# A change to a kernel

A Trainium2 kernel in raw Bass. Each change is traced through the code before it is run; then its result is given, and at the end why.

## The inputs

From the reference program:

~~~python
kernel_name = 'mk_conv_attn_hybrid_d2_conv_nchw384_r2_262ab9'
~~~

The reference program's inputs, by name, type and shape:

~~~text
x: float32 [32, 192, 32, 32]
L0_conv_w_qkv: float32 [576, 192]
L0_conv_b_qkv: float32 [576]
L0_conv_temperature: float32 [8, 1, 1]
L0_conv_w_proj: float32 [192, 192]
L0_conv_b_proj: float32 [192]
L1_attn_Wq: float32 [192, 192]
L1_attn_Wk: float32 [192, 192]
L1_attn_Wv: float32 [192, 192]
L1_ffn_W1: float32 [768, 192]
L1_ffn_b1: float32 [768]
L1_ffn_W2: float32 [192, 768]
L1_ffn_b2: float32 [192]
~~~

## The kernel

This version passes the check below. Parts that the changes do not touch are left out, as marked.

~~~python
from contextlib import ExitStack
import numpy as np
import concourse.bass as bass
from concourse import mybir
F32 = mybir.dt.float32
F16 = mybir.dt.float16
BF16 = mybir.dt.bfloat16
ALU = mybir.AluOpType
ACT = mybir.ActivationFunctionType
AX = mybir.AxisListType
RMAX = bass.bass_isa.ReduceOp.max
RADD = bass.bass_isa.ReduceOp.add
P = 128
C = 192
CH = C // 2
NTOK = 1024
TT = NTOK // P
XH = 8
XD = C // XH
NH = 6
D = C // NH
HID = 4 * C
MH = HID // P
NGROUPS = 5
LN_EPS = 1e-5
Q_EPS = 1e-5
QB = 128.0
NORM_EPS2 = 1e-24
MASKED = -1e30
WTOP = 16.0
UNITS = NH * TT
KI = UNITS // 3
GROUP = 6
TILES = [(1, 7), (3, 5), (0, 6), (2, 4)]
AHEAD = 3
PV_AT = (8, 11)
BATCH = 4
NBI = KI // BATCH
SUMS = 4
MAXES = 16
OT_AT, BACK_AT = 18, 19
RING = 4
STACKS = 8 * 16
def qtile(n):
    return TILES[n // 6 % 4][n % 2]
def triple_of(n):
    return 2 * (n // 6) + n % 2
def unit_of(k, hh):
    return 6 * (k // 2) + k % 2 + 2 * hh
def last_slot(images):
    return 12 * (NBI * images - 1) + BACK_AT
def triples_at(images, slot):
    return [k for k in range(KI * images) if 6 * (k // 2) + PV_AT[k % 2] == slot]
def batches_at(images, slot, at):
    return [j for j in range(NBI * images) if 12 * j + at == slot]
def batch_tiles(j):
    return sorted(qtile(unit_of(k, 0)) for k in range(BATCH * j, BATCH * j + BATCH))
def place(k):
    return batch_tiles(k // BATCH).index(qtile(unit_of(k, 0)))
def sum_col(n):
    k = triple_of(n)
    return 3 * (BATCH * (k // BATCH % SUMS) + place(k)) + n % 6 // 2
def transposed(images):
    out = []
    for slot in range(last_slot(images) + 1):
        m = slot - AHEAD
        if 0 <= m < UNITS * images:
            out += [(slot, "p", m, c0, min(4, qtile(m) + 1 - c0)) for c0 in range(0, qtile(m) + 1, 4)]
        out += [(slot, "o", j, 0, 0) for j in batches_at(images, slot, BACK_AT)]
    return out
CHUNKS = {images: transposed(images) for images in (2, GROUP)}
PT_IMG = len(CHUNKS[2]) // 4
assert all(len(c) == 2 * PT_IMG * images for images, c in CHUNKS.items())
STEPS = ["xt0", "xt1", "xt2", "xt3", "g0", "g1", "wg0", "wg1", "na", "rb", "u", "mt", "t0", "t1", "t2", "t3",
         "z0", "z1", "z2", "z3", "qk0", "qk1", "qk2", "qk3", "qk4", "qk5", "v0", "v1", "v2", "v3"]
FREES = {"wg0": 2, "wg1": 2, "mt": 2}
LN_PER = 26
XSOFT = 9
FRONT_STEPS = len(STEPS)
NEEDS = {"g0": "xt3", "wg0": "g1", "na": "wg1", "mt": "u", "t0": "mt", "qk0": "z3"}
def bank_of(step):
    return STEPS.index(step) % 2
def freed(step):
    i = STEPS.index(step)
    return sum(FREES.get(s, 1) for s in STEPS[i % 2:i + 1:2])
FRONT_FREES = [freed(STEPS[-2]), freed(STEPS[-1])]
assert FRONT_STEPS % 2 == 0
SLOTS = {"xt0": 0, "xt1": 1, "xt2": 2, "xt3": 4, "g0a": 5, "g0": 6, "g1a": 7, "g1": 8, "wg0": 9, "wg1": 10,
# ... lines 89 to 91 left out
SMALL_SLOTS = {"norms": 12, "rdiag": 13, "logits": 16, "xexp": 17, "attn": 17.5, "ln_stats0": 22, "ln_stats1": 25,
               "ln_norm0": 27, "ln_norm1": 28, "ln_round0": 28.5, "ln_round1": 29}
def hybrid_kernel(nc, x, wa, wb, wv, wpt, bp, temp, w3, w1, b1, w2, b2, out):
    B = x.shape[0]
    GS = B // NGROUPS
    assert GS == GROUP and B - NGROUPS * GS == 2
    ctx = ExitStack()
    with ctx:
        def sb(name, shape, dt=F32):
            return ctx.enter_context(nc.sbuf_tensor(name, shape, dt))
        def sem(name):
            return ctx.enter_context(nc.semaphore(name))
        ident = sb("ident", [P, P])
        ident16 = sb("ident16", [P, P], F16)
# ... lines 106 to 110 left out
        WT = sb("WT", [CH + 1, 2, 2 * C])
        WV = sb("WV", [CH, 2, C + 1])
        WPT = sb("WPT", [CH, 2, C])
        IADD = sb("IADD", [CH + 1, 2, C])
# ... lines 115 to 124 left out
        mrs = sb("mrs", [P, TT])
        negone = sb("negone", [P, TT])
        sc = sb("sc", [P, 64])
        X = sb("X", [CH + 1, 2, NTOK])
        XT = sb("XT", [P, TT, C + 1])
        Z = XT[:, :, 0:C]
        zt = sb("zt", [P, 3, NTOK], F16)
        small = zt[:, :, :].rearrange("p a b -> p (a b)").bitcast(F32)
        G = small[0:CH + 1, 0:2 * (C + 1)].rearrange("p (a b) -> p a b", a=2)
        TK = small[0:CH + 1, 386:386 + 2 * C].rearrange("p (a b) -> p a b", a=2)
        U = small[0:CH, 770:770 + 2 * C].rearrange("p (a b) -> p a b", a=2)
        LOG = small[0:CH, 1154:1154 + 2 * CH].rearrange("p (a b) -> p a b", a=2)
        NK = sb("NK", [CH, 4])
        RD = sb("RD", [CH, 2, CH])
        ATT = RD
        MT = sb("MT", [CH + 1, 2, C])
        hi_z = sb("hi_z", [P, 3 * NTOK], F16)
        QKH = hi_z[:, :].rearrange("p (a b) -> p a b", a=3)
        zcat = hi_z[:, :].rearrange("p (a b) -> p a b", a=TT)
        PROD = hi_z[0:CH + 1, :].bitcast(F32)[:, 0:4 * C].rearrange("p (a b) -> p a b", a=2)
        T0 = sb("T0", [P, 2, TT, C])
        QS0 = sb("QS0", [P, NH, NTOK], F16)
        KS0 = sb("KS0", [P, NH, NTOK], F16)
        V0 = sb("V0", [P, TT, C])
        odd = sb("odd", [P, GS * 3 * NTOK if GS * 3 * NTOK > 18432 else 18432], F16)
        QS1 = odd[:, 0:6144].rearrange("p (a b) -> p a b", a=NH)
        KS1 = odd[:, 6144:12288].rearrange("p (a b) -> p a b", a=NH)
        QKL = odd[:, 12288:15360].rearrange("p (a b) -> p a b", a=3)
        V1 = odd[:, 15360:18432].bitcast(F32).rearrange("p (a b) -> p a b", a=TT)
        QS, KS, V = [QS0, QS1], [KS0, KS1], [V0, V1]
        Z2 = odd[:, 0:GS * 3 * NTOK].rearrange("p (b h j n) -> p b h j n", b=GS, h=2, j=3)
        Y2 = odd[:, 0:GS * 3 * NTOK].bitcast(F32).rearrange("p (b h n) -> p b h n", b=GS, h=2)
        T1 = sb("T1", [P, GS, TT, C])
        BF = T1[:, GS - 1, 0:4, :].rearrange("p t c -> p (t c)")
        T1H = T1[:, :, :, :].rearrange("p b (h t) c -> p b h (t c)", h=2)
        work = sb("work", [P, 9216])
        PS = [work[:, 0:1024].rearrange("p (a b) -> p a b", a=2), work[:, 1024:3072].rearrange("p (a b) -> p a b", a=2)]
        PTS = [work[:, 3072:5120].rearrange("p (a b) -> p a b", a=RING),
               work[:, 5120:9216].rearrange("p (a b) -> p a b", a=RING)]
        H = work[:, 0:512 * MH].rearrange("p (m n) -> p m n", m=MH)
        HS = work[:, 512 * MH:512 * 3 * MH].bitcast(F16).rearrange("p (h s m n) -> p h s m n", h=2, s=2, m=MH)
        OS = work[0:CH, 0:4096].rearrange("p (s c n) -> p s c n", s=4, c=2)
        OT = work[:, 4096:4096 + 4 * 4 * C].rearrange("p (s n) -> p s n", s=4)
# ... lines 168 to 170 left out
        stats = sb("stats", [P, TT, 6])
        mv = sb("mv", [P, TT, 2])
        rstd = sb("rstd", [P, TT])
# ... lines 174 to 193 left out
        S = ctx.enter_context(nc.psum_tensor("S", [P, 2, 1024], F32))
        PT = [ctx.enter_context(nc.psum_tensor(f"PT{i}", [P, 512], F32)) for i in range(2)]
        OUT = ctx.enter_context(nc.psum_tensor("OUT", [P, 512], F32))
        FR = ctx.enter_context(nc.psum_tensor("FR", [P, 512], F32))
        FB = [FR[:, :], S[:, 0, 512:1024]]
        Y = [S[:, i // 2, 512 * (i % 2):512 * (i % 2) + 512] for i in range(4)]
        ZP = [FR[:, :], OUT[:, :]]
# ... lines 201 to 218 left out
        stacked = [sem(f"stacked{i}") for i in range(2)]
        scores_full = sem("scores_full")
        max_made = sem("max_made")
        exp_made = sem("exp_made")
# ... lines 223 to 225 left out
        oT_made = sem("oT_made")
        t1_step = sem("t1_step")
        ln2_step = sem("ln2_step")
        rstd2_made = sem("rstd2_made")
        z2lo_made = sem("z2lo_made")
        z2t_full = sem("z2t_full")
        z2t_made = sem("z2t_made")
        y1_full = sem("y1_full")
        z2_normed = sem("z2_normed")
        z2_rounded = sem("z2_rounded")
# ... lines 236 to 254 left out
        def groups(e, body, tail):
            with e.Fori(0, NGROUPS) as g:
                body(g)
                tail(g)
        LAST = NGROUPS
        def after(g, u, per, n):
            return g * (GS * per) + (u * per + n)
        def wait_freed(e, g, u, step, less=0):
            b = bank_of(step)
            e.wait_ge(front_free[b], after(g, u, FRONT_FREES[b], freed(step) - less))
        def fronts_at(slot, run, parts, fronts):
            for u in range(fronts):
                for name, at in parts:
                    if UNITS * u + int(at) == slot:
                        run(name, u)
        def by_act(i, chunk):
            return chunk[1] == "p" and chunk[3] > 0
        def pt_copy(eng, copy, g, images, i):
            _, _, m, c0, k = CHUNKS[images][i]
            eng.wait_ge(pt_full[i % 2], after(g, 0, PT_IMG, i // 2 + 1))
            if m >= 2 * RING:
                eng.wait_ge(pv_made, after(g, 0, KI, triple_of(m - 2 * RING) + 1))
            copy(PTS[m % 2][:, m // 2 % RING, P * c0:P * (c0 + k)], PT[i % 2][:, 0:P * k]).then_inc(pt_free[i % 2], 1)
        def chunks_at(images, slot):
            return [(i, c) for i, c in enumerate(CHUNKS[images]) if c[0] == slot]
        def alone(e):
            e.sem_inc(passed, 1)
        block = ctx.enter_context(nc.Block())
        @block.sync
        def _(sp):
# ... lines 285 to 290 left out
            def load_x(b):
                sp.dma_start(X[0:CH, :, :], x[b].rearrange("(c p) n -> p c n", p=CH)).then_inc(x_in, 16)
            def front(g, u, more):
                if more:
                    sp.wait_ge(front_full, after(g, u, FRONT_STEPS, STEPS.index("t3") + 1))
                    load_x(g * GS + (u + 1))
                sp.wait_ge(qklo_made, after(g, u, 6, 6))
                for grp in range(2):
                    for r, stack, srcs in ((grp, QS, (QKH, QKL, QKH, QKL)), (2 + grp, KS, (QKH, QKH, QKL, QKL))):
                        for part in range(4):
                            sp.dma_start(stack[u % 2][32 * part:32 * part + 32, 3 * grp:3 * grp + 3, :],
                                         srcs[part][32 * r:32 * r + 32, :, :]).then_inc(stacked[grp], 16)
            def store(b, s, n):
                hf = s % 2
                sp.wait_ge(os_made, n)
                sp.dma_start(out[b].rearrange("(c p) n -> p c n", p=CH)[:, :, 512 * hf:512 * hf + 512],
                             OS[:, s, :, :]).then_inc(stored[s], 16)
# ... lines 308 to 314 left out
            def body(g):
                for u in range(GS):
                    front(g, u + 1, True)
            def group_tail(g):
                with sp.Fori(0, GS // 2) as b2:
                    for s in range(4):
                        store(g * GS + b2 * 2 + s // 2, s, g * (2 * GS) + b2 * 4 + (s + 3))
# ... lines 322 to 328 left out
        def _(pool):
# ... lines 330 to 350 left out
            pool.affine_select(out=bm, in_=bm, compare_op=ALU.is_ge, fill=MASKED, base=XD - 1,
                               pattern=[[0, 2], [XD, CH // XD], [0, XD]], channel_multiplier=-1).then_inc(cst_made, 1)
            pool.tensor_copy(ident16[:, :], ident[:, :]).then_inc(cst_made, 1)
            pool.tensor_copy(identb[:, :], ident[:, :]).then_inc(cst_made, 1)
            pool.wait_ge(prep, 3)
# ... lines 356 to 360 left out
            def front(g, u):
                pool.wait_ge(norm2_made, after(g, u, 1, 1))
                pool.tensor_tensor(NK[:, :], NK[:, :], halfneg[0:CH, 0:4], ALU.pow).then_inc(rnorm_made, 1)
                pool.wait_ge(ln_step, after(g, u, LN_PER, 16))
                pool.tensor_tensor(rstd[:, :], mv[:, :, 1], epst[:, :], ALU.add).then_inc(rstd_made, 1)
                pool.wait_ge(rstd_made, after(g, u, 2, 1))
                pool.tensor_tensor(rstd[:, :], rstd[:, :], halfneg[:, 0:TT], ALU.pow).then_inc(rstd_made, 1)
                for hf in range(2):
                    pool.wait_ge(ln_step, after(g, u, LN_PER, 25 + hf))
                    ts = slice(4 * hf, 4 * hf + 4)
                    pool.tensor_tensor(zcat[:, ts, C:2 * C], Z[:, ts, :], zcat[:, ts, 0:C],
                                       ALU.subtract).then_inc(zlo_made, 1)
            front(0, 0)
            def body(g):
                for u in range(GS):
                    front(g, u + 1)
            def group_tail(g):
                with pool.Fori(0, GS) as b:
                    ab = pool.snap(g * GS + b)
                    pool.wait_ge(ln2_step, ab * 16 + 16)
                    pool.wait_ge(z2_normed, ab * 8 + 8)
                    pool.tensor_tensor(rstd[:, :], mv[:, :, 1], epst[:, :], ALU.add).then_inc(rstd2_made, 1)
                    pool.tensor_tensor(mrs[:, :], mv[:, :, 0], negone[:, :], ALU.mult).then_inc(rstd2_made, 1)
                    pool.wait_ge(rstd2_made, ab * 4 + 1)
                    pool.tensor_tensor(rstd[:, :], rstd[:, :], halfneg[:, 0:TT], ALU.pow).then_inc(rstd2_made, 1)
                    pool.wait_ge(rstd2_made, ab * 4 + 3)
                    pool.tensor_tensor(mrs[:, :], mrs[:, :], rstd[:, :], ALU.mult).then_inc(rstd2_made, 1)
                    for hf in range(2):
                        pool.wait_ge(z2_rounded, ab * 2 + (hf + 3))
                        ts = slice(4 * hf, 4 * hf + 4)
                        pool.tensor_tensor(zcat[:, ts, C:2 * C], Z[:, ts, :], zcat[:, ts, 0:C],
                                           ALU.subtract).then_inc(z2lo_made, 1)
                pool.wait_ge(max1_step, (g + 1) * (GS * MH + 1) + MH)
                alone(pool)
                pool.partition_all_reduce(gam1, run1, P, RMAX).then_inc(gam1_made, 1)
                pool.wait_ge(max2_step, (g + 1) * (GS * 2 + 1))
                alone(pool)
                pool.partition_all_reduce(gam2, run2, P, RMAX).then_inc(gam2_made, 1)
            groups(pool, body, group_tail)
            front(LAST, 1)
        @block.tensor
        def _(pe):
# ... lines 403 to 407 left out
            def front_part(name, g, u):
                FR = FB[bank_of({"g0a": "g0", "g1a": "g1"}.get(name, name))]
                if name not in ("g0", "g1"):
                    step = {"g0a": "g0", "g1a": "g1"}.get(name, name)
                    i = STEPS.index(step)
                    if i >= 2:
                        wait_freed(pe, g, u, STEPS[i - 2])
                    elif u:
                        wait_freed(pe, g, u - 1, STEPS[i - 2])
                    if step in NEEDS:
                        wait_freed(pe, g, u, NEEDS[step])
# ... lines 419 to 472 left out
                elif name.startswith("qk"):
                    i = int(name[2:])
                    m, hf = i // 2, i % 2
                    for j in range(3):
                        for w in (W3h, W3l):
                            last = mm(FR, w[:, j, P * m:P * m + P], zt[:, j, 512 * hf:512 * hf + 512],
                                      start=(j == 0 and w is W3h), stop=(j == 2 and w is W3l))
                else:
                    k = int(name[1:])
                    for t in range(2):
                        for j in range(3):
                            for w in (W3h, W3l):
                                last = mm(FR[:, C * t:C * t + C], zt[:, j, (2 * k + t) * P:(2 * k + t + 1) * P],
                                          w[:, j, 2 * C:3 * C], start=(j == 0 and w is W3h),
                                          stop=(j == 2 and w is W3l))
                last.then_inc(front_full, 1)
            def turn_z(bank, k):
                v = bank.bitcast(F16).rearrange("p (j n) -> p j n", j=4)
                for t in range(2):
                    for j in range(3):
                        last = tr(v[:, j, P * t:P * t + P], zcat[:, 2 * k + t, P * j:P * j + P], ident16[:, :])
                return last
            pe.sem_inc(ot_full, 4)
            pe.sem_inc(y2_full, 4)
            pe.sem_inc(z2t_full, 4)
            pe.sem_inc(z2lo_made, 2)
            for name in SLOTS:
                front_part(name, 0, 0)
            def attention(g, images, fronts):
                for n in range(last_slot(images) + 1):
                    if n < UNITS * images:
                        u, h, qt = n // UNITS, 3 * (n % UNITS // 24) + n % 6 // 2, qtile(n)
                        if n % 24 == 0:
                            pe.wait_ge(stacked[n % UNITS // 24], after(g, u, STACKS, STACKS))
                        if n >= 2:
                            pe.wait_ge(exp_made, after(g, 0, UNITS, n - 1))
                        q = QS[u % 2][:, h, P * qt:P * qt + P]
                        w = P * (qt + 1)
                        for c0 in range(0, w, 512):
                            mm(S[:, n % 2, c0:min(w, c0 + 512)], q, KS[u % 2][:, h, c0:min(w, c0 + 512)],
                               start=True, stop=c0 + 512 < w)
                        mm(S[:, n % 2, w - P:w], identb[:, :], causal[:, :], start=False,
                           stop=True).then_inc(scores_full, 1)
                    for i, (_, kind, m, c0, k) in chunks_at(images, n):
                        bank = PT[i % 2]
                        if kind == "p" and c0 == 0:
                            pe.wait_ge(exp_made, after(g, 0, UNITS, m + 1))
                        if kind == "p":
                            if i >= 2:
                                pe.wait_ge(pt_free[i % 2], after(g, 0, PT_IMG, i // 2))
                            for j in range(c0, c0 + k):
                                last = tr(bank[:, P * (j - c0):P * (j - c0) + P], PS[m % 2][:, m // 2 % 2, P * j:P * j + P],
                                          ident[:, :])
                            last.then_inc(pt_full[i % 2], 1)
                    for k in triples_at(images, n):
                        u, grp, qt = k // KI, k % KI // 8, qtile(unit_of(k, 0))
                        done = [i for i, c in enumerate(CHUNKS[images]) if c[1] == "p" and c[2] <= unit_of(k, 2)]
                        for b in range(2):
                            pe.wait_ge(pt_free[b], after(g, 0, PT_IMG, max(i for i in done if i % 2 == b) // 2 + 1))
                        if k % KI == 0:
                            for step in STEPS[-2:]:
                                wait_freed(pe, g, u, step)
                        if k and k % BATCH == 0:
                            pe.wait_ge(oT_made, after(g, 0, NBI, k // BATCH))
                        o = P * place(k)
                        for j in range(qt + 1):
                            for hh in range(3):
                                h = 3 * grp + hh
                                last = mm(OUT[32 * hh:32 * hh + 32, o:o + P],
                                          V[u % 2][:, j, D * h:D * h + D], PTS[k % 2][:, unit_of(k, hh) // 2 % RING, P * j:P * j + P],
                                          start=(j == 0), stop=(j == qt), tile_position=(0, 32 * hh))
                        last.then_inc(pv_made, 1)
                    for i, (_, kind, j, _, _) in chunks_at(images, n):
                        if kind == "o":
                            pe.wait_ge(pt_free[i % 2], after(g, 0, PT_IMG, i // 2))
                            pe.wait_ge(oT_made, after(g, 0, NBI, j + 1))
                            for q in range(BATCH):
                                last = tr(PT[i % 2][:, CH * q:CH * q + CH], oT[:, P * q:P * q + P],
                                          ident[0:CH, 0:CH])
                            last.then_inc(pt_full[i % 2], 1)
                    fronts_at(n, lambda name, u: front_part(name, g, u + 1), SLOTS.items(), fronts)
            def ffn1(rhs, bank, i):
                for j in range(3):
                    last = mm(bank, W1b[:, j, P * (i % 6):P * (i % 6) + P], rhs[:, j, :],
                              start=(j == 0), stop=(j == 2))
                return last
            def turn_out(src, hf):
                for c in range(2):
                    for t in range(4):
                        o = 512 * c + P * t
                        last = tr(S[0:CH, hf, o:o + P], src(t, c), ident[:, :])
                return last
            def body(g):
                attention(g, GS, GS)
            def group_tail(g):
                nb = g + 1
                pe.wait_ge(t1_step, nb * (GS * 3 * NBI))
                for i in range(2):
                    pe.wait_ge(front_free[i], nb * (GS * FRONT_FREES[i]) + FRONT_FREES[i])
                for st in stacked:
                    pe.wait_ge(st, nb * (GS * STACKS) + STACKS)
                alone(pe)
                def turn_z2(ab, k):
                    if k % 2 == 0:
                        pe.wait_ge(z2lo_made, ab * 2 + (k // 2 + 3))
                    if k >= 2:
                        pe.wait_ge(z2t_made, ab * 4 + (k - 1))
                    turn_z(ZP[k % 2], k).then_inc(z2t_full, 1)
                def y1(b, ab, ab1):
                    for m in range(MH):
                        if m == 0:
                            pe.wait_ge(z2t_made, ab * 4 + 4)
                            alone(pe)
                        pe.wait_ge(max1_step, ab * MH + g + (m + MH - 1))
                        alone(pe)
                        for hf in range(2):
                            bank = S[:, m % 2, 512 * hf:512 * hf + 512]
                            mm(bank, B1S[:, P * m:P * m + P], onesb[:, :].broadcast_to([P, 512]), start=True, stop=False)
                            for j in range(3):
                                last = mm(bank, W1b[:, j, P * m:P * m + P], Z2[:, b, hf, j, :], start=False, stop=(j == 2))
                        last.then_inc(y1_full, 1)
                        if ab1 is not None and 1 <= m <= 4:
                            turn_z2(ab1, m - 1)
                for k in range(4):
                    turn_z2(g * GS, k)
                with pe.Fori(0, GS - 1) as b:
                    ab = pe.snap(g * GS + b)
                    y1(b, ab, pe.snap(ab + 1))
                y1(GS - 1, g * GS + (GS - 1), None)
                pe.wait_ge(max1_step, nb * (GS * MH) + g + MH)
                alone(pe)
                def y(b, ab, hf):
                    for m in range(MH):
                        i = MH * hf + m
                        pe.wait_ge(gelu_made, ab * 12 + (i + 1))
                        ffn1(Z2[:, b, hf], Y[i % 4], m).then_inc(y_full, 1)
                def y2(ab, hf):
                    pe.wait_ge(hlo_made, ab * MH + 3 * (hf + 2))
                    alone(pe)
                    for tp in range(2 * hf, 2 * hf + 2):
                        pe.wait_ge(y2_made, ab * 4 + (tp + 1))
                        for t in range(2):
                            o = P * (2 * (tp % 2) + t)
                            for m in range(MH):
                                for part in range(2):
                                    last = mm(PT[tp % 2][:, C * t:C * t + C], HS[:, hf, part, m, o:o + P], W2b[:, m, :],
                                              start=(m == 0 and part == 0), stop=(m == MH - 1 and part == 1))
                        last.then_inc(y2_full, 1)
                y(0, g * GS, 0)
                with pe.Fori(0, GS - 1) as b:
# ... lines 623 to 631 left out
                with pe.Fori(0, GS // 2) as b2:
                    ab = pe.snap(g * GS + b2 * 2)
                    for s in range(4):
                        pe.wait_ge(o_step, ab * 4 + (4 * (s // 2) + s % 2 + 3))
                        pe.wait_ge(os_made, ab * 2 + (s + 1))
                        turn_out(lambda t, c: OT[:, s, C * t + CH * c:C * t + CH * c + CH], s % 2).then_inc(ot_full, 1)
                pe.wait_ge(os_made, nb * (2 * GS) + 2)
            groups(pe, body, group_tail)
            attention(LAST, 2, 1)
            pe.wait_ge(t1_step, B * 3 * NBI)
            for u in range(2):
                for hf in range(2):
                    pe.wait_ge(os_made, 2 * GS * LAST + 2 * u + hf + 1)
                    turn_out(lambda t, c: T1[:, u, 4 * hf + t, CH * c:CH * c + CH], hf).then_inc(ot_full, 1)
        @block.scalar
        def _(act):
            A = nc.scalar.activation
# ... lines 649 to 654 left out
            def front_part(name, g, u):
                f = u % 2
                FR = FB[bank_of(name)] if name in STEPS else None
                if name in ("g0a", "g1a", "na", "rb"):
                    return
                if name == "xexp":
                    act.wait_ge(xsoft, after(g, u, XSOFT, 6))
                    for j in range(2):
                        A(ATT[:, j, :], LOG[:, j, :], ACT.Exp, bias=xmax[:, j:j + 1],
                          accum_out=xsum[:, j:j + 1]).then_inc(xexp_made, 1)
                    return
                if name not in STEPS or name == "mt":
                    return
                act.wait_ge(front_full, after(g, u, FRONT_STEPS, STEPS.index(name) + 1))
                if name.startswith("xt"):
                    k = int(name[2:])
                    o = A(XT[:, 2 * k:2 * k + 2, :], FR[:, 0:2 * (C + 1)].rearrange("p (t c) -> p t c", t=2), ACT.Copy)
                elif name in ("g0", "g1"):
                    c, m = int(name[1]), CH + 1 - int(name[1])
                    o = A(G[0:m, c, :], FR[0:m, 0:C + 1], ACT.Copy)
                elif name in ("wg0", "wg1"):
                    c, m = int(name[2]), CH + 1 - int(name[2])
                    wait_freed(act, g, u, name, 1)
                    o = A(TK[0:m, c, :], FR[0:m, C:2 * C], ACT.Copy)
                elif name == "u":
                    o = A(U[:, :, :], FR[0:CH, 0:2 * C].rearrange("p (a b) -> p a b", a=2), ACT.Copy)
                elif name[0] == "t":
                    k = int(name[1:])
                    o = A(T0[:, f, 2 * k:2 * k + 2, :], FR[:, 0:2 * C].rearrange("p (a b) -> p a b", a=2), ACT.Copy)
                elif name[0] == "z":
                    k = int(name[1:])
                    v = FR.bitcast(F16).rearrange("p (j n) -> p j n", j=4)
                    o = A(zt[:, :, 256 * k:256 * k + 256], v[:, 0:3, :], ACT.Copy)
                elif name.startswith("qk"):
                    i = int(name[2:])
                    A(QKH[:, i // 2, 512 * (i % 2):512 * (i % 2) + 512], FR, ACT.Copy,
                      scale=qkback).then_inc(qkhi_made, 1)
                    return
                else:
                    k = int(name[1:])
                    o = A(V[f][:, 2 * k:2 * k + 2, :], FR[:, 0:2 * C].rearrange("p (a b) -> p a b", a=2), ACT.Copy,
                          scale=vback)
                o.then_inc(front_free[bank_of(name)], 1)
            order = list(SLOTS.items()) + [("xexp", SMALL_SLOTS["xexp"])]
            order.sort(key=lambda a: a[1])
            for name, _ in order:
                front_part(name, 0, 0)
            def attention(g, images, fronts):
                for n in range(last_slot(images) + 1):
                    for j in batches_at(images, n, OT_AT):
                        act.wait_ge(pv_made, after(g, 0, KI, BATCH * (j + 1)))
                        if j >= 1:
                            act.wait_ge(t1_step, after(g, 0, 3 * NBI, 3 * (j - 1) + 2))
                        A(oT[:, :], OUT[0:CH, :], ACT.Copy).then_inc(oT_made, 1)
                    if n < UNITS * images:
                        act.wait_ge(max_made, after(g, 0, UNITS, n + 1))
                        if n >= 4:
                            i = max(i for i, c in enumerate(CHUNKS[images]) if c[1] == "p" and c[2] == n - 4)
                            act.wait_ge(pt_full[i % 2], after(g, 0, PT_IMG, i // 2 + 1))
                        w = P * (qtile(n) + 1)
                        A(PS[n % 2][:, n // 2 % 2, 0:w], S[:, n % 2, 0:w], ACT.Exp, bias=nmax[:, n % MAXES:n % MAXES + 1],
                          accum_out=rowsum[:, sum_col(n):sum_col(n) + 1]).then_inc(exp_made, 1)
                    for i, c in chunks_at(images, n):
                        if by_act(i, c):
                            pt_copy(act, lambda o, x: A(o, x, ACT.Copy), g, images, i)
                    fronts_at(n, lambda name, u: front_part(name, g, u + 1), order, fronts)
            def put_out(s, full):
                act.wait_ge(ot_full, full)
                A(OS[:, s, :, :], S[0:CH, s % 2, :].rearrange("p (c n) -> p c n", c=2), ACT.Copy).then_inc(os_made, 1)
            def body(g):
                attention(g, GS, GS)
            def group_tail(g):
                def norm_z2(b, ab):
                    act.wait_ge(rstd2_made, ab * 4 + 4)
                    act.wait_ge(z2lo_made, ab * 2 + 2)
                    act.wait_ge(z2t_full, ab * 4 + 4)
                    for hf in range(2):
                        alone(act)
                        for t in range(4 * hf, 4 * hf + 4):
                            A(Z[:, t, :], T1[:, b, t, :], ACT.Identity, bias=mrs[:, t:t + 1],
                              scale=rstd[:, t:t + 1]).then_inc(z2_normed, 1)
                        act.wait_ge(z2_normed, ab * 8 + (4 * hf + 12))
                        alone(act)
                        A(zcat[:, 4 * hf:4 * hf + 4, 0:C], Z[:, 4 * hf:4 * hf + 4, :], ACT.Copy).then_inc(z2_rounded, 1)
                def put_z2(b, ab):
                    for k in range(4):
                        act.wait_ge(z2t_full, ab * 4 + (k + 5))
                        alone(act)
                        zv = ZP[k % 2].bitcast(F16).rearrange("p (j n) -> p j n", j=4)
                        A(Z2[:, b, k // 2, :, 256 * (k % 2):256 * (k % 2) + 256], zv[:, 0:3, :],
                          ACT.Copy).then_inc(z2t_made, 1)
                with act.Fori(0, GS) as b:
                    ab = act.snap(g * GS + b)
                    norm_z2(b, ab)
                    put_z2(b, ab)
                act.wait_ge(quant1_step, (g + 1) * 4)
                with act.Fori(0, GS) as b:
                    ab = act.snap(g * GS + b)
                    for i in range(12):
                        act.wait_ge(y_full, ab * 12 + (i + 1))
                        if i % 2 == 0:
                            act.wait_ge(hlo_made, ab * MH + (i // 2 + 1))
                        A(H[:, i % MH, :], Y[i % 4], ACT.Gelu, bias=rb1[:, i % MH:i % MH + 1],
                          scale=r1).then_inc(gelu_made, 1)
                        if i % MH == 4:
                            hf = i // MH
                            act.wait_ge(gelu_made, ab * 12 + (MH * hf + 8))
                            alone(act)
                            act.wait_ge(y2_full, ab * 4 + (2 * hf + 2))
                            A(HS[:, hf, 0, 2:4, :], H[:, 2:4, :], ACT.Copy).then_inc(hhi_copied, 1)
                with act.Fori(0, GS // 2) as b2:
                    a2 = act.snap(g * (GS // 2) + b2)
                    for s in range(4):
                        act.wait_ge(stored[s], a2 * 16 + 16)
                        put_out(s, a2 * 4 + (s + 5))
                for s in range(4):
                    act.wait_ge(stored[s], (g + 1) * (GS // 2 * 16) + 16)
# ... lines 772 to 777 left out
        def _(dve):
# ... lines 779 to 794 left out
            def link(ins):
                chain[0] += 1
                ins.then_inc(prep, 1)
                dve.wait_ge(prep, chain[0])
# ... lines 799 to 827 left out
            v.memset(X[CH:CH + 1, 0, :], 1.0).then_inc(w_ready, 1)
            def layer_norm(src, step, step_base, rs_sem, rs_value, part, tiles=range(TT)):
                if part == "stats":
                    for t in tiles:
                        v.bn_stats(stats[:, t, :], src(t)).then_inc(step, 1)
                    for i, t in enumerate(tiles):
                        dve.wait_ge(step, step_base + (2 * tiles[0] + i + 1))
                        alone(dve)
                        v.bn_aggr(mv[:, t, :], stats[:, t, :]).then_inc(step, 1)
                elif part == "norm":
                    dve.wait_ge(rs_sem, rs_value)
# ... lines 839 to 841 left out
                else:
                    dve.wait_ge(step, step_base + 16 + tiles[-1] + 1)
                    ts = slice(tiles[0], tiles[-1] + 1)
                    v.tensor_copy(zcat[:, ts, 0:C], Z[:, ts, :]).then_inc(step, 1)
            def front_part(name, g, u):
                f = u % 2
                step = {"norms": "na", "logits": "rb"}.get(name, name)
                FR, free = (FB[bank_of(step)], front_free[bank_of(step)]) if step in STEPS else (None, None)
                if name in ("wg0", "wg1"):
                    c, m = int(name[2]), CH + 1 - int(name[2])
                    if name == "wg0" and u:
                        for st in stacked:
                            dve.wait_ge(st, after(g, u, STACKS, 0))
                    dve.wait_ge(front_full, after(g, u, FRONT_STEPS, STEPS.index(name) + 1))
                    v.tensor_tensor(PROD[0:m, c, :], FR[0:m, 0:2 * C], WT[0:m, c, :], ALU.mult).then_inc(free, 1)
                elif name == "norms":
                    dve.wait_ge(front_full, after(g, u, FRONT_STEPS, STEPS.index("na") + 1))
                    v.tensor_scalar(NK[:, :], FR[0:CH, C:C + 4], NORM_EPS2, None, ALU.max).then_inc(norm2_made, 1)
                    v.tensor_copy(LOG, FR[0:CH, 256:256 + C].rearrange("p (a b) -> p a b", a=2)).then_inc(free, 1)
# ... lines 861 to 865 left out
                elif name == "logits":
                    dve.wait_ge(front_full, after(g, u, FRONT_STEPS, STEPS.index("rb") + 1))
                    dve.wait_ge(xsoft, after(g, u, XSOFT, 2))
                    for j in range(2):
# ... lines 870 to 884 left out
                elif name == "mt":
                    dve.wait_ge(front_full, after(g, u, FRONT_STEPS, STEPS.index("mt") + 1))
                    for c in range(2):
                        m = CH + 1 - c
# ... lines 889 to 910 left out
            dve.wait_ge(bias_parts_in, 48)
            tops = BF.bitcast(BF16).rearrange("p (n two) -> p n two", two=2)[:, :, 1]
            link(v.tensor_tensor(BF[64:P, :], BF[64:P, :], tops[64:P, :], ALU.subtract))
            link(v.tensor_tensor(BF[96:P, :], BF[96:P, :], tops[96:P, :], ALU.subtract))
            link(v.tensor_copy(B1S[:, :], tops))
            later = sorted([(name, at + name.startswith("qk")) for name, at in order], key=lambda a: a[1])
            def add_to_t1(g, i, j):
                base = after(g, 0, 3 * NBI, 3 * j)
                dve.wait_ge(pt_full[i % 2], after(g, 0, PT_IMG, i // 2 + 1))
                n = 3 * BATCH
                u, grp, qts = j // NBI, j % NBI // 2, batch_tiles(j)
                ts, cols = slice(qts[0], qts[-1] + 1, 2), slice(CH * grp, CH * grp + CH)
                t1 = T1[:, u, ts, cols]
                v.reciprocal(rsums[:, :], rowsum[:, n * (j % SUMS):n * (j % SUMS) + n]).then_inc(t1_step, 1)
                dve.wait_ge(t1_step, base + 1)
                v.tensor_tensor(t1.rearrange("p t (h d) -> p t h d", h=3),
                                PT[i % 2][:, 0:BATCH * CH].rearrange("p (t h d) -> p t h d", t=BATCH, h=3),
                                rsums[:, :].rearrange("p (t h) -> p t h", t=BATCH).unsqueeze(3).broadcast_to(
                                    [P, BATCH, 3, D]), ALU.mult).then_inc(t1_step, 1)
                dve.wait_ge(t1_step, base + 2)
                dve.sem_inc(pt_free[i % 2], 1)
                v.tensor_tensor(t1, t1, T0[:, u % 2, ts, cols], ALU.add).then_inc(t1_step, 1)
            def attention(g, images, fronts):
                for n in range(last_slot(images) + 2):
                    if n < UNITS * images:
                        dve.wait_ge(scores_full, after(g, 0, UNITS, n + 1))
                        v.tensor_reduce(nmax[:, n % MAXES:n % MAXES + 1], S[:, n % 2, 0:P * (qtile(n) + 1)], AX.X, ALU.max,
                                        negate=True).then_inc(max_made, 1)
                    for i, c in chunks_at(images, n):
                        if c[1] == "p" and not by_act(i, c):
                            pt_copy(dve, v.tensor_copy, g, images, i)
                    for i, c in chunks_at(images, n):
                        if c[1] == "o":
                            add_to_t1(g, i, c[2])
                    fronts_at(n, lambda name, u: front_part(name, g, u + 1), later, fronts)
            def body(g):
                attention(g, GS, GS)
            def group_tail(g):
                nb = g + 1
                for st in stacked:
                    dve.wait_ge(st, nb * (GS * STACKS) + STACKS)
                def stats2(b, tiles):
                    for t in tiles:
                        v.bn_stats(stats[:, t, :], T1[:, b, t, :]).then_inc(ln2_step, 1)
                def aggregate2(ab):
                    dve.wait_ge(z2_normed, ab * 8 + 8)
                    dve.wait_ge(ln2_step, ab * 16 + 8)
                    alone(dve)
                    for t in range(TT):
                        v.bn_aggr(mv[:, t, :], stats[:, t, :]).then_inc(ln2_step, 1)
                def max_y1(b, ab, m):
                    dve.wait_ge(y1_full, ab * MH + (m + 1))
                    alone(dve)
                    v.tensor_reduce(gm1[:, b, m:m + 1], S[:, m % 2, :], AX.X, ALU.max,
                                    apply_absolute_value=True).then_inc(max1_step, 1)
                for b in range(2):
                    if b:
                        dve.wait_ge(ln2_step, g * (GS * 16) + 16)
                    stats2(b, range(TT))
                    aggregate2(g * GS + b)
                with dve.Fori(0, GS - 2) as b:
                    ab = dve.snap(g * GS + b)
                    for m in range(MH):
                        max_y1(b, ab, m)
                        if m == 1:
                            dve.wait_ge(ln2_step, ab * 16 + 32)
                            alone(dve)
                        if 1 <= m <= 2:
                            stats2(dve.snap(b + 2), range(4 * m - 4, 4 * m))
                        if m == 3:
                            aggregate2(dve.snap(ab + 2))
                for b in range(GS - 2, GS):
                    for m in range(MH):
                        max_y1(b, g * GS + b, m)
                dve.wait_ge(max1_step, nb * (GS * MH) + g + MH)
                v.tensor_reduce(run1, gm1[:, :, :], AX.XY, ALU.max).then_inc(max1_step, 1)
                dve.wait_ge(gam1_made, nb)
                q0 = g * 4
                v.tensor_scalar(ge, gam1, Q_EPS, None, ALU.add).then_inc(quant1_step, 1)
# ... lines 990 to 1011 left out
                def put_y2(b, ab, hf):
                    for tp in range(2 * hf, 2 * hf + 2):
                        dve.wait_ge(y2_full, ab * 4 + (tp + 5))
                        o = 2 * C * (tp % 2)
                        v.tensor_tensor(Y2[:, b, tp // 2, o:o + 2 * C].rearrange("p (a c) -> p a c", a=2),
                                        PT[tp % 2][:, 0:2 * C].rearrange("p (a c) -> p a c", a=2),
                                        B2[:, :].unsqueeze(1).broadcast_to([P, 2, C]), ALU.add).then_inc(y2_made, 1)
                def max_y2(b, ab, hf):
                    dve.wait_ge(y2_made, ab * 4 + (2 * hf + 4))
                    alone(dve)
                    v.tensor_reduce(gm[:, b, hf:hf + 1], Y2[:, b, hf], AX.X, ALU.max,
                                    apply_absolute_value=True).then_inc(max2_step, 1)
# ... lines 1024 to 1037 left out
                max_y2(GS - 1, ab, 1)
                dve.wait_ge(max2_step, nb * (2 * GS) + g)
                v.tensor_reduce(run2, gm[:, :, :], AX.XY, ALU.max).then_inc(max2_step, 1)
                dve.wait_ge(gam2_made, nb)
                q0 = g * 5
                v.tensor_scalar(ge2, gam2, Q_EPS, None, ALU.add).then_inc(quant2_step, 1)
# ... lines 1044 to 1065 left out
def kernel(x, L0_conv_w_qkv, L0_conv_b_qkv, L0_conv_temperature, L0_conv_w_proj, L0_conv_b_proj, L1_attn_Wq,
# ... lines 1067 to 1072 left out
    B = x.shape[0]
# ... lines 1074 to 1093 left out
    args = [nc.dram_tensor(k, a.shape, F32, kind="ExternalInput").ap() for k, a in arrays.items()]
    out = nc.dram_tensor("out_y", (B, C, NTOK), F32, kind="ExternalOutput").ap()
# ... lines 1096 to 1099 left out
~~~

## The check

Each version is built for the chip and then run in the instruction-level simulator with its race detector on. The run must end, and the outputs must be finite and agree with the reference within bounds. A version can fail by a data race, a semaphore race, a deadlock, NaN or inf, wrong values, a read of memory that it has not written, or a refusal by the build. The simulator fills memory that was never written with NaN and refuses most reads of bytes that still belong to an earlier tile.

## Change 1, to the kernel above

~~~diff
--- before.py
+++ after.py
@@ -41,6 +41,8 @@
 OT_AT, BACK_AT = 18, 19
 RING = 4
 STACKS = 8 * 16
+EARLY = {270: "stats0", 271: "stats1", 272: "aggregate", 277: "norm0", 278: "norm1", 283: "next_stats0",
+         284: "next_stats1", 285: "next_aggregate", 286: "turn0", 287: "turn1", 288: "turn2", 289: "turn3"}
 def qtile(n):
     return TILES[n // 6 % 4][n % 2]
 def triple_of(n):
@@ -152,6 +154,7 @@
         QKL = odd[:, 12288:15360].rearrange("p (a b) -> p a b", a=3)
         V1 = odd[:, 15360:18432].bitcast(F32).rearrange("p (a b) -> p a b", a=TT)
         QS, KS, V = [QS0, QS1], [KS0, KS1], [V0, V1]
+        zcat0 = odd[:, 6144:9216].rearrange("p (a b) -> p a b", a=TT)
         Z2 = odd[:, 0:GS * 3 * NTOK].rearrange("p (b h j n) -> p b h j n", b=GS, h=2, j=3)
         Y2 = odd[:, 0:GS * 3 * NTOK].bitcast(F32).rearrange("p (b h n) -> p b h n", b=GS, h=2)
         T1 = sb("T1", [P, GS, TT, C])
@@ -375,8 +378,7 @@
                 for u in range(GS):
                     front(g, u + 1)
             def group_tail(g):
-                with pool.Fori(0, GS) as b:
-                    ab = pool.snap(g * GS + b)
+                def ln2(ab, zc):
                     pool.wait_ge(ln2_step, ab * 16 + 16)
                     pool.wait_ge(z2_normed, ab * 8 + 8)
                     pool.tensor_tensor(rstd[:, :], mv[:, :, 1], epst[:, :], ALU.add).then_inc(rstd2_made, 1)
@@ -388,8 +390,11 @@
                     for hf in range(2):
                         pool.wait_ge(z2_rounded, ab * 2 + (hf + 3))
                         ts = slice(4 * hf, 4 * hf + 4)
-                        pool.tensor_tensor(zcat[:, ts, C:2 * C], Z[:, ts, :], zcat[:, ts, 0:C],
+                        pool.tensor_tensor(zc[:, ts, C:2 * C], Z[:, ts, :], zc[:, ts, 0:C],
                                            ALU.subtract).then_inc(z2lo_made, 1)
+                ln2(g * GS, zcat0)
+                with pool.Fori(1, GS) as b:
+                    ln2(pool.snap(g * GS + b), zcat)
                 pool.wait_ge(max1_step, (g + 1) * (GS * MH + 1) + MH)
                 alone(pool)
                 pool.partition_all_reduce(gam1, run1, P, RMAX).then_inc(gam1_made, 1)
@@ -486,11 +491,11 @@
                                           w[:, j, 2 * C:3 * C], start=(j == 0 and w is W3h),
                                           stop=(j == 2 and w is W3l))
                 last.then_inc(front_full, 1)
-            def turn_z(bank, k):
+            def turn_z(bank, k, zc=zcat):
                 v = bank.bitcast(F16).rearrange("p (j n) -> p j n", j=4)
                 for t in range(2):
                     for j in range(3):
-                        last = tr(v[:, j, P * t:P * t + P], zcat[:, 2 * k + t, P * j:P * j + P], ident16[:, :])
+                        last = tr(v[:, j, P * t:P * t + P], zc[:, 2 * k + t, P * j:P * j + P], ident16[:, :])
                 return last
             pe.sem_inc(ot_full, 4)
             pe.sem_inc(y2_full, 4)
@@ -551,6 +556,15 @@
                                           ident[0:CH, 0:CH])
                             last.then_inc(pt_full[i % 2], 1)
                     fronts_at(n, lambda name, u: front_part(name, g, u + 1), SLOTS.items(), fronts)
+                    if images == GS and EARLY.get(n, "").startswith("turn"):
+                        k = int(EARLY[n][-1])
+                        if k < 2:
+                            wait_freed(pe, g, GS, STEPS[k - 2])
+                            pe.wait_ge(z2lo_made, after(g, 0, 2, 3))
+                        else:
+                            pe.wait_ge(z2lo_made, after(g, 0, 2, 4))
+                            pe.wait_ge(z2t_made, after(g, 0, 4, k - 1))
+                        turn_z(FB[k % 2], k, zcat0).then_inc(z2t_full, 1)
             def ffn1(rhs, bank, i):
                 for j in range(3):
                     last = mm(bank, W1b[:, j, P * (i % 6):P * (i % 6) + P], rhs[:, j, :],
@@ -566,7 +580,8 @@
                 attention(g, GS, GS)
             def group_tail(g):
                 nb = g + 1
-                pe.wait_ge(t1_step, nb * (GS * 3 * NBI))
+                pe.wait_ge(exp_made, nb * (GS * UNITS))
+                pe.wait_ge(oT_made, nb * (GS * NBI))
                 for i in range(2):
                     pe.wait_ge(front_free[i], nb * (GS * FRONT_FREES[i]) + FRONT_FREES[i])
                 for st in stacked:
@@ -593,8 +608,6 @@
                         last.then_inc(y1_full, 1)
                         if ab1 is not None and 1 <= m <= 4:
                             turn_z2(ab1, m - 1)
-                for k in range(4):
-                    turn_z2(g * GS, k)
                 with pe.Fori(0, GS - 1) as b:
                     ab = pe.snap(g * GS + b)
                     y1(b, ab, pe.snap(ab + 1))
@@ -699,6 +712,19 @@
             order.sort(key=lambda a: a[1])
             for name, _ in order:
                 front_part(name, 0, 0)
+            def norm_z2(b, ab, hf, zc):
+                alone(act)
+                for t in range(4 * hf, 4 * hf + 4):
+                    A(Z[:, t, :], T1[:, b, t, :], ACT.Identity, bias=mrs[:, t:t + 1],
+                      scale=rstd[:, t:t + 1]).then_inc(z2_normed, 1)
+                act.wait_ge(z2_normed, ab * 8 + (4 * hf + 12))
+                alone(act)
+                A(zc[:, 4 * hf:4 * hf + 4, 0:C], Z[:, 4 * hf:4 * hf + 4, :], ACT.Copy).then_inc(z2_rounded, 1)
+            def put_z2(b, ab, k, bank):
+                act.wait_ge(z2t_full, ab * 4 + (k + 5))
+                alone(act)
+                zv = bank.bitcast(F16).rearrange("p (j n) -> p j n", j=4)
+                A(Z2[:, b, k // 2, :, 256 * (k % 2):256 * (k % 2) + 256], zv[:, 0:3, :], ACT.Copy).then_inc(z2t_made, 1)
             def attention(g, images, fronts):
                 for n in range(last_slot(images) + 1):
                     for j in batches_at(images, n, OT_AT):
@@ -718,35 +744,27 @@
                         if by_act(i, c):
                             pt_copy(act, lambda o, x: A(o, x, ACT.Copy), g, images, i)
                     fronts_at(n, lambda name, u: front_part(name, g, u + 1), order, fronts)
+                    if images == GS and EARLY.get(n, "").startswith("norm"):
+                        act.wait_ge(rstd2_made, after(g, 0, 4, 4))
+                        norm_z2(0, g * GS, int(EARLY[n][-1]), zcat0)
+                    if images == GS and EARLY.get(n, "").startswith("turn"):
+                        k = int(EARLY[n][-1])
+                        put_z2(0, g * GS, k, FB[k % 2])
             def put_out(s, full):
                 act.wait_ge(ot_full, full)
                 A(OS[:, s, :, :], S[0:CH, s % 2, :].rearrange("p (c n) -> p c n", c=2), ACT.Copy).then_inc(os_made, 1)
             def body(g):
                 attention(g, GS, GS)
             def group_tail(g):
-                def norm_z2(b, ab):
+                with act.Fori(1, GS) as b:
+                    ab = act.snap(g * GS + b)
                     act.wait_ge(rstd2_made, ab * 4 + 4)
                     act.wait_ge(z2lo_made, ab * 2 + 2)
                     act.wait_ge(z2t_full, ab * 4 + 4)
                     for hf in range(2):
-                        alone(act)
-                        for t in range(4 * hf, 4 * hf + 4):
-                            A(Z[:, t, :], T1[:, b, t, :], ACT.Identity, bias=mrs[:, t:t + 1],
-                              scale=rstd[:, t:t + 1]).then_inc(z2_normed, 1)
-                        act.wait_ge(z2_normed, ab * 8 + (4 * hf + 12))
-                        alone(act)
-                        A(zcat[:, 4 * hf:4 * hf + 4, 0:C], Z[:, 4 * hf:4 * hf + 4, :], ACT.Copy).then_inc(z2_rounded, 1)
-                def put_z2(b, ab):
+                        norm_z2(b, ab, hf, zcat)
                     for k in range(4):
-                        act.wait_ge(z2t_full, ab * 4 + (k + 5))
-                        alone(act)
-                        zv = ZP[k % 2].bitcast(F16).rearrange("p (j n) -> p j n", j=4)
-                        A(Z2[:, b, k // 2, :, 256 * (k % 2):256 * (k % 2) + 256], zv[:, 0:3, :],
-                          ACT.Copy).then_inc(z2t_made, 1)
-                with act.Fori(0, GS) as b:
-                    ab = act.snap(g * GS + b)
-                    norm_z2(b, ab)
-                    put_z2(b, ab)
+                        put_z2(b, ab, k, ZP[k % 2])
                 act.wait_ge(quant1_step, (g + 1) * 4)
                 with act.Fori(0, GS) as b:
                     ab = act.snap(g * GS + b)
@@ -914,6 +932,16 @@
             link(v.tensor_tensor(BF[96:P, :], BF[96:P, :], tops[96:P, :], ALU.subtract))
             link(v.tensor_copy(B1S[:, :], tops))
             later = sorted([(name, at + name.startswith("qk")) for name, at in order], key=lambda a: a[1])
+            def stats2(b, tiles):
+                for t in tiles:
+                    v.bn_stats(stats[:, t, :], T1[:, b, t, :]).then_inc(ln2_step, 1)
+            def aggregate2(ab):
+                dve.wait_ge(z2_normed, ab * 8 + 8)
+                alone(dve)
+                dve.wait_ge(ln2_step, ab * 16 + 8)
+                alone(dve)
+                for t in range(TT):
+                    v.bn_aggr(mv[:, t, :], stats[:, t, :]).then_inc(ln2_step, 1)
             def add_to_t1(g, i, j):
                 base = after(g, 0, 3 * NBI, 3 * j)
                 dve.wait_ge(pt_full[i % 2], after(g, 0, PT_IMG, i // 2 + 1))
@@ -943,31 +971,28 @@
                         if c[1] == "o":
                             add_to_t1(g, i, c[2])
                     fronts_at(n, lambda name, u: front_part(name, g, u + 1), later, fronts)
+                    if images == GS and n in EARLY:
+                        part = EARLY[n].removeprefix("next_")
+                        b = int(part != EARLY[n])
+                        if part == "stats0" and b:
+                            dve.wait_ge(ln2_step, after(g, 0, 16, 16))
+                            alone(dve)
+                        if part.startswith("stats"):
+                            stats2(b, range(4 * int(part[-1]), 4 * int(part[-1]) + 4))
+                        elif part == "aggregate":
+                            aggregate2(g * GS + b)
             def body(g):
                 attention(g, GS, GS)
             def group_tail(g):
                 nb = g + 1
                 for st in stacked:
                     dve.wait_ge(st, nb * (GS * STACKS) + STACKS)
-                def stats2(b, tiles):
-                    for t in tiles:
-                        v.bn_stats(stats[:, t, :], T1[:, b, t, :]).then_inc(ln2_step, 1)
-                def aggregate2(ab):
-                    dve.wait_ge(z2_normed, ab * 8 + 8)
-                    dve.wait_ge(ln2_step, ab * 16 + 8)
                     alone(dve)
-                    for t in range(TT):
-                        v.bn_aggr(mv[:, t, :], stats[:, t, :]).then_inc(ln2_step, 1)
                 def max_y1(b, ab, m):
                     dve.wait_ge(y1_full, ab * MH + (m + 1))
                     alone(dve)
                     v.tensor_reduce(gm1[:, b, m:m + 1], S[:, m % 2, :], AX.X, ALU.max,
                                     apply_absolute_value=True).then_inc(max1_step, 1)
-                for b in range(2):
-                    if b:
-                        dve.wait_ge(ln2_step, g * (GS * 16) + 16)
-                    stats2(b, range(TT))
-                    aggregate2(g * GS + b)
                 with dve.Fori(0, GS - 2) as b:
                     ab = dve.snap(g * GS + b)
                     for m in range(MH):
~~~

### Trace

1. The diff, hunk by hunk.
- `EARLY` maps slots 270–289 to LN2 work for images 0 and 1.
- `zcat0 = odd[:, 6144:9216]` is a new f16 view `[P, 8, 384]`.
- Pool: the body becomes `ln2(ab, zc)`; image 0 uses `zcat0`, images 1–5 use `zcat`.
- PE: `turn_z` takes `zc`. The four turns of image 0 move to slots 286–289, into `FB` instead of `ZP`. The tail's `t1_step` wait becomes waits on `exp_made` and `oT_made`.
- ACT: `norm_z2` and `put_z2` move outward and take a half or a `k`. Image 0 runs in slots 277–278 and 286–289; the tail loop starts at 1.
- DVE: `stats2` and `aggregate2` for images 0 and 1 move into `attention`. The `stacked` wait stays at the head of `group_tail`, with an `alone` added.

2. Slot arithmetic. `KI` is 48/3 = 16 and `NBI` is 4. `last_slot(6)` is 12·23 + 19 = 295, so PE and ACT run slots 0–295 and every `EARLY` slot is reached. For the last group call `images` is 2, so the guard `images == GS` skips the early work there. `group_tail` runs only for the five full groups.

3. Does `zcat0` overwrite live keys? Columns 6144–9215 are heads 0–2 of `KS1`. Image 5 is the last odd image of the group; its heads 0–2 serve units 240–263. At slot 277 ACT has waited for `max_made` of unit 277, which DVE issues after `scores_full` for 278 units, so those matmuls are complete. The front at `u = 5` prepares image 6, which is even and fills `QS0` and `KS0`. That closes it. `Z2[:, 0]` is columns 0–3071, heads 0–2 of `QS1`, covered by the same count. `zcat0` coincides with `Z2[:, 2]`, which ACT writes only after the tail's `z2t_full` waits.

4. Do the early turns hit a bank in use? `FB[1]` is `S[:, 0, 512:1024]`. Even units have tiles 1, 3, 0, 2, so their width is at most 512 and stays in the first bank; odd units use `S[:, 1]`. For `k < 2`, `wait_freed(pe, g, GS, STEPS[k - 2])` asks for (6g + 7)·`FRONT_FREES`, the end of image 6's front, the same total as in the tail. For `k` = 2, 3 the `z2t_made` waits ask for one and two puts. The exact slots of v2 and v3 in `SLOTS` are left out, so whether they precede 286 cannot be checked.

5. Are `stats`, `mv`, `rstd` and `Z` free? Image 6's front uses them at 240 + 22 … 240 + 29, so DVE is done at 269, ahead of `stats0` at 270. Pool finishes its front subtracts, which read `Z`, before its `ln2`, and ACT writes `Z` only after four `rstd2_made` counts. `next_stats0` waits for 16 `ln2_step` counts, and image 1's aggregate waits `z2_normed` at `ab * 8 + 8`, met by ACT's norms of image 0 at 277 and 278. Pool has read `mv` by then, because ACT's norms need its products. No cycle shows: DVE 272 → Pool → ACT 277/278 → Pool low half → PE 286 → ACT 286.

6. Does replacing PE's `t1_step` wait lose an order? `exp_made` covers the readers of `S`, since each exp follows its max. `oT_made` covers `OUT`, which `ZP[1]` reuses. The `PT` banks come back only in `y2`, far behind DVE's adds by way of the maxima chain. Nothing is lost there.

7. Now the removed DVE block, with the waits that preceded it. `hi_z` holds both `QKH` and `zcat`. SP's stacking of image 6 reads `QKH` by DMA: `srcs[part][32 * r:32 * r + 32, :, :]`, incrementing `stacked`. Before the change every LN2 statistic of the group came after DVE's `for st in stacked: dve.wait_ge(st, nb * (GS * STACKS) + STACKS)`. So `ln2_step`, then `rstd2_made`, then ACT's write of `zcat` all followed the DMAs. Image 0 now avoids `hi_z` through `zcat0`. Image 1 still uses `zcat`.

8. Is image 1's `zcat` write ordered after those DMAs by another route? Take g = 0, ab = 1, at ACT's first tail trip.
- `rstd2_made` ≥ 8: Pool needs `ln2_step` ≥ 32. DVE supplies 16 for image 0 and 16 for image 1 by slot 285, before its `stacked` wait.
- `z2lo_made` ≥ 4: initial 2 plus Pool's two for image 0.
- `z2t_full` ≥ 8: initial 4 plus PE's four turns at 286–289, before PE's tail `stacked` wait.
- `z2_normed` ≥ 20 for the first half: ACT's own norms.

9. The remaining waiters on `stacked` are checked. PE's attention wait at `n % 24 == 0` reaches at most u = 5, count 6·128 = 768; image 6 needs 896. DVE's `wg0` wait for image 6 asks `after(g, 5 + 1, STACKS, 0)` = 768, also short. ACT's printed attention, front and tail contain no `stacked` wait, and Pool's printed `front` and `ln2` contain none. ACT's slots 290–295 wait on `pv_made`, `t1_step` and `pt_full`, none of which descends from image 6's stacks. `front_free` counts PSUM evacuations, not DMA completion.

10. Could DMA issue order help? The DMAs start after `qklo_made`, and ahead of ACT's copy nothing but their semaphore could show that they have read `QKH`. The Trainium skill's page "DMA: Bandwidth & Descriptors" says that only the full increment tells that all the data of a transfer has landed; no ACT predecessor waits for it. So `A(zc[:, 4 * hf:4 * hf + 4, 0:C], …)` with `zc = zcat` writes bytes that the `QKH` DMAs may still be reading. Both cover `hi_z` columns across the 128 partitions. Pool's subtract into `zc[:, ts, C:2 * C]` for image 1 has the same gap.

11. Weighing. The views, banks and counts of image 0 close. The missing order between image 6's stack DMAs and image 1's `zcat` write exists on every schedule, in the first group already, though whether the bytes change depends on timing. An early deadlock over the unseen v2/v3 slots is only possible. The forecast is a data race on `hi_z`.

Verdict before the run: it fails with a data race (chance of passing: 10 in 100).

### Result

The version failed with a data race.

~~~text
RaceCondition: Single-core race (core 0)
WRITE(hi_z) without proper synchronization with prior op READ(hi_z) that updates stacked0 to 816, but this WRITE only waited on stacked0 >= 768. The prior op is SDMA packets on HWDGE queue of SP (qSPDynamicHW) engines 0,1,2,3,4,5,6,7,8,9,10,11,12,13,14,15 (#120 on engine 0).
Prior Instruction I-262 :  SP DMACopy out=[dt.float16@QS0_set+393216:[[6144, 32], [1, 3072]]] in=[dt.float16@hi_z_set:[[3072, 32], [1, 3072]]] queue=qSPDynamicHW mode=Copy oob_is_err=True cce_op=AluOpType.bypass single_packet=False ant_dge_precooked=False  update:S[stacked0]+=16
Current Instruction I-14467 : ACT Activation out=[dt.float16@hi_z_set:[[3072, 128], [384, 4], [1, 192]]] in=[dt.float32@XT_set:[[1544, 128], [193, 4], [1, 192]], 0, 1, 0] func=ActivationFunctionType.Copy  update:S[z2_rounded]++1
~~~

## Trying a fix

Steps 7 to 10 found this. I-262 is part 2 of image 6's query stacking, 768 + 3·16 = 816 on `stacked0`; I-14467 is image 1's `zcat` rounding. ACT needs both semaphores at 896 before its tail loop; Pool's low half then follows `z2_rounded`.

~~~diff
--- before.py
+++ after.py
@@ -757,4 +757,7 @@
                 attention(g, GS, GS)
             def group_tail(g):
+                for st in stacked:
+                    act.wait_ge(st, (g + 1) * (GS * STACKS) + STACKS)
+                    alone(act)
                 with act.Fori(1, GS) as b:
                     ab = act.snap(g * GS + b)
~~~

Both waits ask for 896 in the first group, the DVE and PE total, so every `QKH` read precedes image 1's write. Image 0 stays early. SP's stacks need nothing from ACT's tail, so no cycle appears, and later increments follow DVE's wait for the same counts. The risk is a second race behind this one, in the early turns or the left-out lines; the checked views and counts make it the smaller chance. Chance of passing: 83 in 100.

The patched version passed the check.

The pass confirms the order added for `hi_z`; the patched version was not run on a chip. That later increments of `stacked` follow DVE's wait rests partly on left-out lines, those that raise `qklo_made`. The patch cures the fault and keeps the early work of images 0 and 1. It gives up one overlap: image 1's norms into `Z`, which do not touch `hi_z`, now also wait for image 6's stacks. Waiting just before the rounding copy into `zcat` would be narrower; no run tested that place.

## Why change 1 failed

The rule is in the Trainium skill's page "DMA: Bandwidth & Descriptors": only the full semaphore count shows that a transfer is finished, so a compute engine may overwrite bytes that a DMA reads only where the write is ordered after the end of that read, as by a wait for that count, its own or another engine's. Before the change DVE's `stacked` wait stood ahead of the group's LN2 statistics, and ACT's copy inherited it through `ln2_step` and `rstd2_made`. A chip could therefore stack overwritten queries or keys, though a late DMA is needed (not run).

The trace in hindsight. The forecast was right. Steps 7 to 9 decided it: the moved statistics leave the `stacked` wait behind, and the waits still ahead of ACT's copy fall short of the seventh image's count.

Step 10 rightly named ACT's copy into `zcat`. Its matching gap in Pool's subtract was not reported by the run, and the patched version orders it through `z2_rounded`.

Step 4 left open whether v2 and v3 precede slot 286, since the `SLOTS` lines are left out. The patched version keeps the early turns and its run ended, so that possible deadlock did not occur. The `zcat0` view, which closed in step 3, passed there too.

To carry over. When work is moved ahead of a semaphore wait, list every later read or write, on any engine, that was ordered only through that wait. Check aliased buffers that a DMA still reads, and compare the remaining count with the one needed.
